# A change to a kernel

A Trainium2 kernel in raw Bass. Each change is traced through the code before it is run; then its result is given, and at the end why.

## The inputs

From the reference program:

~~~python
kernel_name = 'mk_decoder_postln_d1_seqx_r4_29e252'
~~~

The reference program's inputs, by name, type and shape:

~~~text
x: float32 [16, 256, 512]
ctx_2048: float32 [16, 256, 512]
L0_attn_Wq: float32 [512, 512]
L0_attn_bq: float32 [512]
L0_attn_Wk: float32 [512, 512]
L0_attn_bk: float32 [512]
L0_attn_Wv: float32 [512, 512]
L0_attn_bv: float32 [512]
L0_attn_Wo: float32 [512, 512]
L0_attn_bo: float32 [512]
L0_xattn_time_decay: float32 [512]
L0_xattn_time_first: float32 [512]
L0_ffn_W_gate: float32 [16, 512]
L0_ffn_W_qkv: float32 [1536, 512]
~~~

## The kernel

This version passes the check below. Parts that the changes do not touch are left out, as marked.

~~~python
import concourse.bass as bass
from concourse import mybir
from contextlib import ExitStack
NB, S, D = 16, 256, 512
NH, HD = 16, 32
P = 128
CC = D // P
TT = S // P
NG = 4
HG = NH // NG
VW = 2 * HD
SCALE = float(HD) ** -0.5
EPS = 1e-5
MASKED = -1e30
START_MAX = -1e38
NOW_HIGH = 60.0
W_Q, W_K, W_V, W_O, W_FQ, W_FK, W_FV = range(7)
NW = 7
PA_JOBS, PA_Q, PA_K, PA_V, PA_WO = 8, 0, 2, 4, 6
PF_JOBS, PF_X2, PF_Q, PF_K, PF_V = 7, 0, 1, 3, 5
A_JOBS, A_M, A_OT = 8, (0, 1, 3, 5), (2, 4, 6, 7)
F_JOBS, F_KT, F_M = 5, 0, (1, 2, 3, 4)
F_LINKS, F_LINK_K3, F_LINK_PICKED = 25, 12, 15
A_LINKS, W_LINKS = 5, 1
TILES = 3 * NG
W_JOBS, W_X1J, W_YJ, W_X2J, W_GATE, W_GATE_T = 7, 0, 2, 4, 5, 6
CONSTS = 2
def build(nc, x_d, xT_d, ctxT_d, weights_d, gate_d, ch_bias_d, row_bias_d, decay_d, first_d, out_d):
    f32, f32r, bf16 = mybir.dt.float32, mybir.dt.float32r, mybir.dt.bfloat16
    ALU, ACT, AX = mybir.AluOpType, mybir.ActivationFunctionType, mybir.AxisListType
    V, A, T, G = nc.vector, nc.scalar, nc.tensor, nc.gpsimd
    ctx = ExitStack()
    with ctx:
        def sb(name, shape, dt=f32):
            return ctx.enter_context(nc.sbuf_tensor(name, shape, dt))
        def overlaid(name, size, *tensors):
            base = nc.sbuf_base
            sb(name, [P, size // 4])
            return [nc.alloc_sbuf_tensor_at(n, shape, dt, offset=base + at) for n, shape, dt, at in tensors]
        def pb(name):
            return ctx.enter_context(nc.psum_tensor(name, [P, 512], f32))
        def sem(name):
            return ctx.enter_context(nc.semaphore(name))
        w_hi = sb("w_hi", [P, NW, CC, D], f32r)
        w_lo = sb("w_lo", [P, NW, CC, D], f32r)
        gate_hi = sb("gate_hi", [P, CC, NH], f32r)
        gate_lo = sb("gate_lo", [P, CC, NH], f32r)
        q_stack = sb("q_stack", [P, NH, S], f32r)
        HC = CC // 2
        behind = NH * S * 4 * (NG - 1) // NG
# ... lines 51 to 68 left out
        v_f = sb("v_f", [P, TT, HD + 1])
        prob0 = sb("prob0", [P, HG, S])
        prob1, o_ch = overlaid("prob1_region", HG * P * 4, ("prob1", [P, HG, P], f32, 0),
                               ("o_ch", [P, HG // 2, S], f32, 0))
        o_tok = sb("o_tok", [P, TT, HG * HD])
# ... lines 74 to 116 left out
        k3 = sb("k3", [P, TT, 3, HD], f32r)
        pp = pb("pp")
        pt = pb("pt")
        sq = [pb("sq0"), pb("sq1")]
        sk = [pb("sk0"), pb("sk1")]
        po = pb("po")
        pw = pb("pw")
        load_w = [sem(f"load_w{i}") for i in range(4)]
        load_c, load_xr, load_xa = sem("load_c"), sem("load_xr"), sem("load_xa")
        load_v = [sem(f"load_v{i}") for i in range(2)]
        w_split_hi, w_split_lo = sem("w_split_hi"), sem("w_split_lo")
        consts, zero_done = sem("consts"), sem("zero_done")
        xt_hi_ready, xt_ready, xa_ready = sem("xt_hi_ready"), sem("xt_ready"), sem("xa_ready")
        a_job, a_free, f_job, f_free = sem("a_job"), sem("a_free"), sem("f_job"), sem("f_free")
        pa_job, pa_free, pf_job, pf_free = sem("pa_job"), sem("pa_free"), sem("pf_job"), sem("pf_free")
        pa_hi, pf_hi, ot_hi, x2_hi = sem("pa_hi"), sem("pf_hi"), sem("ot_hi"), sem("x2_hi")
        a_sq, a_max, f_sq, f_max = sem("a_sq"), sem("a_max"), sem("f_sq"), sem("f_max")
        a_mhi, f_mhi = sem("a_mhi"), sem("f_mhi")
        a_sk, a_exp, f_sk, f_exp = sem("a_sk"), sem("a_exp"), sem("f_sk"), sem("f_exp")
        a_pv, a_och, f_pv, f_och = sem("a_pv"), sem("a_och"), sem("f_pv"), sem("f_och")
        a_po, a_norm, f_po, f_norm = sem("a_po"), sem("a_norm"), sem("f_po"), sem("f_norm")
        a_stk = [sem(f"a_stk{g}") for g in range(NG)]
        f_stk = [sem(f"f_stk{g}") for g in range(NG)]
        a_mrow = [sem(f"a_mrow{g}") for g in range(NG)]
        f_mrow = [sem(f"f_mrow{g}") for g in range(NG)]
        w_job, w_free = sem("w_job"), sem("w_free")
        w_pp, w_even, w_relu = sem("w_pp"), sem("w_even"), sem("w_relu")
        w_carry, w_first, w_now, w_evr, w_scan = sem("w_carry"), sem("w_first"), sem("w_now"), sem("w_evr"), sem("w_scan")
        w_den, w_rec, w_yr, w_ones = sem("w_den"), sem("w_rec"), sem("w_yr"), sem("w_ones")
        ln_stat = [sem(f"ln_stat{n}") for n in range(3)]
        ln_rstd = [sem(f"ln_rstd{n}") for n in range(3)]
        x1_ready, x2_ready, x3_ready = sem("x1_ready"), sem("x2_ready"), sem("x3_ready")
        g_ready, g_summed = sem("g_ready"), sem("g_summed")
        stored = sem("stored")
        dve_a, dve_w, dve_f, dve_once = sem("dve_a"), sem("dve_w"), sem("dve_f"), sem("dve_once")
        pool_w, pool_once, act_once = sem("pool_w"), sem("pool_once"), sem("act_once")
        pool_ln = [sem(f"pool_ln{n}") for n in range(3)]
        ln_biased = sem("ln_biased")
        def slot(n):
            if n % 4 < 2:
                return xb[:, n % 4, :]
            return (w_y, w_ev)[n % 2][:].rearrange("p c t -> p (c t)")
        def wait(eng, s, value):
            if not isinstance(value, int) or value > 0:
                eng.wait_ge(s, value)
        class Chain:
            def __init__(self, eng, s, per, b):
                self.eng, self.s, self.base, self.per, self.n = eng, s, per * b, per, 0
            def mark(self, ins):
                ins.then_inc(self.s, 1)
                self.n += 1
            def wait(self):
                self.eng.wait_ge(self.s, self.base + self.n)
            def link(self, ins):
                self.mark(ins)
                self.wait()
            def close(self):
                assert self.n == self.per, self.n
        def values_done(b):
            return PA_JOBS * NB if isinstance(b, int) and b == NB else PA_JOBS * b + PA_WO
        block = ctx.enter_context(nc.Block())
        @block.sync
        def _(sp):
            def load_xr_of(b, stk, count):
                for g in range(NG):
                    wait(sp, stk[g], count)
                sp.dma_start(x_raw[:], xT_d[b].rearrange("(c p) t -> p c t", p=P)).then_inc(load_xr, 16)
            def stack(dst, lo, src, g, s):
                sp.dma_start(dst[lo:lo + HD, HG * g:HG * (g + 1), :].bitcast(f32),
                             src[HD * g:HD * (g + 1), :, :].bitcast(f32)).then_inc(s, 16)
            def stack_max(b, g, job, jobs, s_mhi, s_free, mrow):
                wait(sp, s_mhi, NG * b + g + 1)
                for part in range(2):
                    if part:
                        wait(sp, s_free, jobs * b + job[g] + 1)
                    row = 3 * HD + part
                    sp.dma_start(q_stack[row:row + 1, HG * g:HG * (g + 1), :].bitcast(f32),
                                 max_rows[:, part, :].bitcast(f32)).then_inc(mrow[g], 16)
            def load_ctx(b, c):
                if c >= HC:
                    wait(sp, w_den, 2 * (CC * b + c - HC + 1))
                sp.dma_start(w_val[:, c % HC, :], ctxT_d[b, P * c:P * (c + 1)]).then_inc(load_v[c % HC], 16)
            def store(b):
                wait(sp, x3_ready, b + 1)
                sp.dma_start(out_d[b].rearrange("(c p) d -> p c d", p=P), xb[:]).then_inc(stored, 16)
            def q_stacks(b, jobs, job, s_free, groups, s_used, used, stk):
                if jobs is not None:
                    wait(sp, s_free, jobs * b + job + 2)
                for g in groups:
                    if s_used is not None:
                        wait(sp, s_used, used + 3 * (g + 1))
                    for lo, src in ((0, q_hi), (HD, q_hi), (2 * HD, q_lo)):
                        stack(q_stack, lo, src, g, stk[g])
            def k_stacks(b, groups):
                if groups[0] == 0:
# ... lines 212 to 220 left out
            def load_weights(*which):
                for w in which:
                    for n in range(CC * w, CC * (w + 1)):
                        wait(sp, w_split_lo, n - 3)
                        sp.dma_start(slot(n), weights_d[w, n % CC]).then_inc(load_w[n % 4], 16)
            def max_a(b, g):
                stack_max(b, g, A_M, A_JOBS, a_mhi, a_free, a_mrow)
            def max_f(b, g):
                stack_max(b, g, F_M, F_JOBS, f_mhi, f_free, f_mrow)
            def iteration(t, do_a, prev, nxt):
                b = t - 1
                if prev and not (isinstance(t, int) and t < 2):
                    store(t - 2)
                if do_a:
                    max_a(t, 1)
                    if not prev:
                        load_weights(W_FQ)
                    k_stacks(t, range(NG - 1, NG))
                if do_a:
                    max_a(t, 2)
                    if not prev:
                        load_weights(W_FK)
                    wait(sp, x2_ready, t)
                    sp.dma_start(xa[:], x_d[t].rearrange("(c p) d -> p c d", p=P)).then_inc(load_xa, 16)
                if prev:
                    q_stacks(b, PF_JOBS, PF_Q, pf_free, range(NG - 1), a_sk if do_a else None, TILES * t, f_stk)
                if do_a:
                    max_a(t, 3)
                    if not prev:
                        load_weights(W_FV)
                if prev:
                    q_stacks(b, None, None, None, range(NG - 1, NG), a_sk if do_a else None, TILES * t, f_stk)
                if nxt:
                    if prev:
                        load_xr_of(t + 1, f_stk, 48 * t)
                    else:
                        load_xr_of(t + 1, a_stk, 96 * (t + 1))
                if prev:
                    max_f(b, 0)
                    if do_a:
                        wait(sp, dve_f, F_LINKS * b + F_LINK_PICKED)
                if do_a:
                    load_ctx(t, 0)
                    load_ctx(t, 1)
                if prev:
                    max_f(b, 1)
                    max_f(b, 2)
                if nxt:
                    q_stacks(t + 1, PA_JOBS, PA_Q, pa_free, range(NG - 2), f_sk if prev else None, TILES * b, a_stk)
                if prev:
                    max_f(b, 3)
                if nxt:
                    k_stacks(t + 1, range(1))
                if do_a:
                    load_ctx(t, 2)
                    load_ctx(t, 3)
                if nxt:
                    q_stacks(t + 1, None, None, None, range(NG - 2, NG), f_sk if prev else None, TILES * b, a_stk)
                    k_stacks(t + 1, range(1, 2))
                    max_a(t + 1, 0)
                    k_stacks(t + 1, range(2, 3))
            sp.dma_start(ch_bias[:], ch_bias_d).then_inc(load_c, 16)
# ... lines 283 to 290 left out
            load_weights(W_O)
            max_a(0, 0)
            iteration(0, True, False, True)
            iteration(1, True, True, True)
            with sp.Fori(2, NB - 1) as t:
                iteration(t, True, True, True)
            iteration(NB - 1, True, True, False)
            iteration(NB, False, True, False)
            store(NB - 1)
            sp.wait_ge(stored, 16 * NB)
        @block.tensor
        def _(pe):
            def products(out, lhs, rhs, middle=None, at=CC // 2):
                for c in range(CC):
                    if middle is not None and c == at:
                        middle()
                    (lh, ll), (rh, rl) = lhs(c), rhs(c)
                    T.matmul(out, lh, rh, start=(c == 0), stop=False, skip_group_check=True)
                    T.matmul(out, lh, rl, start=False, stop=False, skip_group_check=True)
                    mm = T.matmul(out, ll, rh, start=False, stop=(c == CC - 1), skip_group_check=True)
                return mm
            def weight(w, lo, n):
                return lambda c: (w_hi[:, w, c, lo:lo + n], w_lo[:, w, c, lo:lo + n])
            def tokens(lo, n, hi_t=xt_hi, lo_t=xt_lo):
                return lambda c: (hi_t[:, c, lo:lo + n], lo_t[:, c, lo:lo + n])
            def channels_out(w, pair, middle=None):
                for i in range(2):
                    if middle is not None and i == 1:
                        middle()
                    mm = products(pp[:, S * i:S * (i + 1)], weight(w, P * (2 * pair + i), P), tokens(0, S))
                return mm
            def tokens_out(bank, w, c, hi_t=xt_hi, lo_t=xt_lo, middle=None, at=CC // 2):
                return products(bank[:, 0:D], tokens(P * c, P, hi_t, lo_t), weight(w, 0, D), middle, at)
            def mask(out, tile, heads):
                return T.matmul(out, ident_b[:], tile[:].unsqueeze(1).to_broadcast([P, heads, P]),
                                start=False, stop=True, skip_group_check=True)
            def scores_sq(b, g, tiles, stk, per, key, s_sq, s_max):
                if tiles[0] == 0:
                    pe.wait_ge(stk[g], per * (b + 1))
                for i in tiles:
                    n = 3 * g + i
                    if n >= 2:
                        pe.wait_ge(s_max, TILES * b + n - 1)
                    out = sq[n % 2]
                    if i == 0:
                        for k in range(HG):
                            h = HG * g + k
                            T.matmul(out[:, P * k:P * (k + 1)], q_stack[0:3 * HD, h, 0:P], key(h, 0, P, 3 * HD),
                                     start=(k == 0), stop=False, skip_group_check=True)
                        mm = mask(out[:].rearrange("p (h k) -> p h k", h=HG), mask_qk, HG)
                    else:
                        for k in range(2):
                            h = HG * g + 2 * (i - 1) + k
                            T.matmul(out[:, S * k:S * (k + 1)], q_stack[0:3 * HD, h, P:S], key(h, 0, S, 3 * HD),
                                     start=(k == 0), stop=False, skip_group_check=True)
                        mm = mask(out[:].rearrange("p (h k) -> p h k", h=2)[:, :, P:S], mask_qk, 2)
                    mm.then_inc(s_sq, 1)
            def max_transpose(s_max, count, s_before, before, s_job):
                pe.wait_ge(s_max, count)
                wait(pe, s_before, before)
                T.transpose(pt[0:HG * TT, 0:P], neg_max[:].rearrange("p h c -> p (h c)"),
                            ident[:]).then_inc(s_job, 1)
            def scores_sk(b, g, tiles, mrow, key, s_sk, s_exp, shared):
                if tiles[0] == 0:
                    pe.wait_ge(mrow[g], 32 * (b + 1))
                rows = 3 * HD + 2
                for i in tiles:
                    n = 3 * g + i
                    if n >= 2:
                        pe.wait_ge(s_exp, TILES * b + n - 1)
                    out = sk[n % 2]
                    if shared:
                        h = HG * g + (2 * i if i < 2 else 0)
                        heads, lo, q = (2, 0, slice(0, S)) if i < 2 else (HG, P, slice(P, S))
                        T.matmul(out[:].rearrange("p (h q) -> p h q", h=heads), key(h, lo, P, rows),
                                 q_stack[0:rows, h:h + heads, q], start=True, stop=False, skip_group_check=True)
                    elif i < 2:
                        for k in range(2):
                            h = HG * g + 2 * i + k
                            T.matmul(out[:, S * k:S * (k + 1)], key(h, 0, P, rows), q_stack[0:rows, h, :],
                                     start=(k == 0), stop=False, skip_group_check=True)
                    else:
                        for k in range(HG):
                            h = HG * g + k
                            T.matmul(out[:, P * k:P * (k + 1)], key(h, P, P, rows), q_stack[0:rows, h, P:S],
                                     start=(k == 0), stop=False, skip_group_check=True)
                    if i < 2:
                        mm = mask(out[:].rearrange("p (h q) -> p h q", h=2)[:, :, 0:P], mask_kq, 2)
                    else:
                        mm = mask(out[:].rearrange("p (h q) -> p h q", h=HG), mask_kq, HG)
                    mm.then_inc(s_sk, 1)
            def values(b, g, value, s_exp, s_norm, s_pv):
                if g:
                    pe.wait_ge(s_norm, NG * b + g)
                pe.wait_ge(s_exp, TILES * b + 3 * (g + 1))
                for pair in range(HG // 2):
                    at = S * pair
                    for j in range(2):
                        k = 2 * pair + j
                        T.matmul(po[VW * j:VW * j + HD + 1, at:at + S], value(0, HG * g + k), prob0[:, k, :],
                                 start=True, stop=False, skip_group_check=True)
                    for j in range(2):
                        k = 2 * pair + j
                        mm = T.matmul(po[VW * j:VW * j + HD + 1, at + P:at + S], value(1, HG * g + k), prob1[:, k, :],
                                      start=False, stop=True, skip_group_check=True)
                mm.then_inc(s_pv, 1)
            def turn(b, g, s_och, s_po):
                pe.wait_ge(s_och, NG * b + g + 1)
                for c in range(TT):
                    for pair in range(HG // 2):
                        at = P * (HG // 2 * c + pair)
                        mm = T.transpose(po[:, at:at + P], o_ch[:, pair, P * c:P * (c + 1)], ident[:])
                mm.then_inc(s_po, 1)
            def out_transpose(b, g, s_before, before):
                pe.wait_ge(a_norm, NG * b + g + 1)
                wait(pe, s_before, before)
                for c in range(TT):
                    mm = T.transpose(pt[:, P * c:P * (c + 1)], o_tok[:, c, :], ident[:])
                mm.then_inc(a_job, 1)
            def turn_half(bank, src, half):
                for i in range(HC):
                    for c in range(TT):
                        ch = P * (HC * half + i)
                        mm = T.transpose(bank[:, S * i + P * c:S * i + P * (c + 1)], src[:, c, ch:ch + P], ident[:])
                return mm
            def x1_transpose(b, half):
                pe.wait_ge(x1_ready, b + 1)
                wait(pe, w_free, W_JOBS * b + W_X1J + half)
                turn_half(pw, xa, half).then_inc(w_job, 1)
            def x2_transpose(b):
                pe.wait_ge(x2_ready, b + 1)
                pe.wait_ge(w_free, W_JOBS * b + W_X2J)
                turn_half(pw, xb, 0).then_inc(w_job, 1)
                pe.wait_ge(pa_free, values_done(b + 1))
                turn_half(pp, xb, 1).then_inc(pf_job, 1)
            def y_transpose(b, half):
                pe.wait_ge(w_yr, CC * b + HC * (half + 1))
                pe.wait_ge(w_free, W_JOBS * b + W_YJ + half)
                for c in range(TT):
                    for i in range(HC):
                        at = HC * P * c + P * i
                        mm = T.transpose(pw[:, at:at + P], w_y[:, i, P * c:P * (c + 1)], ident[:])
                mm.then_inc(w_job, 1)
            def key_a(h, lo, n, rows):
                return k_stack[0:rows, h, lo:lo + n]
            def key_f(h, lo, n, rows):
                return kf_stack[0:rows, lo:lo + n]
            def weight_split(b, w):
                if isinstance(b, int) and b == 0:
                    pe.wait_ge(w_split_lo, CC * (w + 1))
            def project_a(b, job, middle=None):
                weight_split(b, (W_Q, W_K, W_V, W_O)[job // 2])
                if job == PA_Q:
                    pe.wait_ge(xt_ready, b + 1)
                if job == PA_WO:
                    wait(pe, pf_free, PF_JOBS * b)
                    pe.wait_ge(a_free, A_JOBS * (b + 1))
                if job != PA_WO:
                    wait(pe, pa_free, PA_JOBS * b + job)
                if job < PA_K:
                    mm = channels_out(W_Q, job - PA_Q)
                elif job < PA_V:
                    mm = channels_out(W_K, job - PA_K)
                elif job < PA_WO:
                    mm = tokens_out(pp, W_V, job - PA_V, middle=middle, at=1 if job == PA_V else CC // 2)
                else:
                    mm = tokens_out(pp, W_O, job - PA_WO, k_hi, k_lo)
                mm.then_inc(pa_job, 1)
            def project_f(b, job, middle=None):
# ... lines 460 to 463 left out
                if job < PF_K:
                    mm = channels_out(W_FQ, job - PF_Q, middle)
                elif job < PF_V:
                    mm = tokens_out(pp, W_FK, job - PF_K)
                else:
                    mm = tokens_out(pp, W_FV, job - PF_V)
                mm.then_inc(pf_job, 1)
            def key_transpose(b, s_before, before):
                pe.wait_ge(dve_f, F_LINKS * b + F_LINK_K3)
                wait(pe, s_before, before)
                for c in range(TT):
                    mm = T.transpose(pt[0:3 * HD, P * c:P * (c + 1)],
                                     k3[:, c, :, :].rearrange("p a d -> p (a d)").bitcast(f32), ident[:])
                mm.then_inc(f_job, 1)
            def gate_logits(b):
                pe.wait_ge(w_free, W_JOBS * b + W_GATE)
                products(pw[0:NH, 0:S], lambda c: (gate_hi[:, c, :], gate_lo[:, c, :]), tokens(0, S)).then_inc(w_job, 1)
            def gate_transpose(b):
                pe.wait_ge(w_free, W_JOBS * b + W_GATE_T)
                for c in range(TT):
                    mm = T.transpose(pw[:, P * c:P * (c + 1)], logit_t[:, P * c:P * (c + 1)], ident[:])
                mm.then_inc(w_job, 1)
            def sq_a(b, g, *tiles):
                scores_sq(b, g, tiles, a_stk, 96, key_a, a_sq, a_max)
            def sq_f(b, g, *tiles):
                scores_sq(b, g, tiles, f_stk, 48, key_f, f_sq, f_max)
            def sk_a(b, g, *tiles):
                scores_sk(b, g, tiles, a_mrow, key_a, a_sk, a_exp, False)
            def sk_f(b, g, *tiles):
                scores_sk(b, g, tiles, f_mrow, key_f, f_sk, f_exp, True)
            def max_a(b, g, s_before=None, before=0):
                if s_before is None:
                    s_before, before = a_free, A_JOBS * b + A_M[g]
                max_transpose(a_max, TILES * b + 3 * (g + 1), s_before, before, a_job)
            def max_f(b, g, s_before=None, before=0):
                if s_before is None:
                    s_before, before = f_free, F_JOBS * b + F_M[g]
                max_transpose(f_max, TILES * b + 3 * (g + 1), s_before, before, f_job)
            def values_a(b, g):
                values(b, g, value_a, a_exp, a_norm, a_pv)
            def values_f(b, g):
                values(b, g, value_f, f_exp, f_norm, f_pv)
            def turn_a(b, g):
                turn(b, g, a_och, a_po)
            def turn_f(b, g):
                turn(b, g, f_och, f_po)
            def iteration(t, do_a, prev, nxt):
                b = t - 1
                a_done = t + 1 if do_a else NB
                if do_a:
                    sq_a(t, 1, 0, 1)
                    sk_a(t, 0, 2)
                    sq_a(t, 1, 2)
                    project_a(t, PA_V + 1, lambda: max_a(t, 1))
                if prev:
                    y_transpose(b, 1)
                if do_a:
                    pe.wait_ge(pa_free, values_done(t))
                    wait(pe, f_norm, NG * b)
                    wait(pe, a_norm, NG * t)
                    values_a(t, 0)
                    sk_a(t, 1, 0, 1)
                    turn_a(t, 0)
                    sq_a(t, 2, 0, 1)
                    sk_a(t, 1, 2)
                if prev:
                    x2_transpose(b)
                if do_a:
                    out_transpose(t, 0, a_free, A_JOBS * t + A_OT[0])
                    sq_a(t, 2, 2)
                    values_a(t, 1)
                    if not prev:
                        max_a(t, 2)
                if prev:
                    project_f(b, PF_Q, (lambda: max_a(t, 2)) if do_a else None)
                if do_a:
                    turn_a(t, 1)
                    sk_a(t, 2, 0, 1)
                    sq_a(t, 3, 0, 1)
                    sk_a(t, 2, 2)
                    out_transpose(t, 1, a_free, A_JOBS * t + A_OT[1])
                if prev:
                    project_f(b, PF_Q + 1)
                if do_a:
                    sq_a(t, 3, 2)
                if prev:
                    gate_logits(b)
                    project_f(b, PF_K)
                    gate_transpose(b)
                if do_a:
                    max_a(t, 3)
                    values_a(t, 2)
                if prev:
# ... lines 557 to 561 left out
                if prev:
                    project_f(b, PF_V)
                    key_transpose(b, a_free, A_JOBS * t + A_OT[2] + 1 if do_a else A_JOBS * NB)
                if do_a:
                    sk_a(t, 3, 2)
                if prev:
                    pe.wait_ge(f_free, F_JOBS * b + F_KT + 1)
                    wait(pe, a_max, TILES * a_done)
                    sq_f(b, 0, 0, 1, 2)
                if do_a:
# ... lines 572 to 577 left out
                if prev:
                    wait(pe, a_exp, TILES * a_done)
                    sk_f(b, 0, 0, 1)
                    sq_f(b, 1, 0, 1)
# ... lines 582 to 586 left out
                if prev:
                    sq_f(b, 1, 2)
                    wait(pe, a_norm, NG * a_done)
                    pe.wait_ge(dve_f, F_LINKS * b + F_LINK_PICKED + 1)
                    if not do_a:
                        max_f(b, 1, a_free, A_JOBS * a_done)
                    values_f(b, 0)
                    if do_a:
                        max_f(b, 1, a_free, A_JOBS * a_done)
                if do_a:
                    project_a(t, PA_WO)
                if prev:
                    turn_f(b, 0)
                    sk_f(b, 1, 0, 1)
                if do_a:
                    project_a(t, PA_WO + 1)
                if prev:
                    sq_f(b, 2, 0, 1)
                    sk_f(b, 1, 2)
                if nxt:
                    project_a(t + 1, PA_Q)
                if prev:
                    sq_f(b, 2, 2)
# ... lines 610 to 643 left out
                if nxt:
                    wait(pe, f_max, TILES * t)
                    wait(pe, a_max, TILES * (t + 1))
                    sq_a(t + 1, 0, 0, 1, 2)
                if prev:
                    turn_f(b, 3)
                if nxt:
                    def between():
                        y_transpose(t, 0)
                        if prev:
                            max_a(t + 1, 0, f_free, F_JOBS * t)
                        else:
                            max_a(t + 1, 0)
                    project_a(t + 1, PA_V, between)
                    if prev:
                        pe.wait_ge(f_exp, TILES * t)
                    else:
                        wait(pe, a_exp, TILES * (t + 1))
                    sk_a(t + 1, 0, 0, 1)
                elif do_a:
                    y_transpose(t, 0)
            def value_a(c, h):
                return v_a[:, c, h, :]
            def value_f(c, h):
                return v_f[:, c, :]
            pe.wait_ge(consts, CONSTS)
# ... lines 670 to 681 left out
        def _(act):
            def split_hi(*which):
                for w in which:
                    for n in range(CC * w, CC * (w + 1)):
                        act.wait_ge(load_w[n % 4], 16 * (n // 4 + 1))
                        A.activation(w_hi[:, w, n % CC, :], slot(n), ACT.Copy).then_inc(w_split_hi, 1)
            def exps(b, g, tiles, s_sk, s_exp):
                for i in tiles:
                    n = 3 * g + i
                    act.wait_ge(s_sk, TILES * b + n + 1)
                    if i < 2:
                        dst = prob0[:, 2 * i:2 * i + 2, :].rearrange("p h q -> p (h q)")
                    else:
                        dst = prob1[:].rearrange("p h q -> p (h q)")
                    A.activation(dst, sk[n % 2][:], ACT.Exp, scale=SCALE).then_inc(s_exp, 1)
            def exps_a(b, g, *tiles):
                exps(b, g, tiles, a_sk, a_exp)
            def exps_f(b, g, *tiles):
                exps(b, g, tiles, f_sk, f_exp)
            def value_copy(b, g, s_pv, s_och):
                act.wait_ge(s_pv, NG * b + g + 1)
                A.activation(o_ch[:].rearrange("p h q -> p (h q)"), po[:], ACT.Copy).then_inc(s_och, 1)
            def copy_a(b, g):
                value_copy(b, g, a_pv, a_och)
            def copy_f(b, g):
                value_copy(b, g, f_pv, f_och)
# ... lines 708 to 714 left out
            def row_hi(b, g, job, jobs, s_job, s_read, read, s_mhi):
                act.wait_ge(s_job, jobs * b + job[g] + 1)
                wait(act, s_read, read)
                A.activation(max_rows[:, 0, :], pt[0:HG * TT, 0:P], ACT.Copy).then_inc(s_mhi, 1)
            def row_hi_a(b, g, s_read=None, read=0):
                if g:
                    s_read, read = a_mrow[g - 1], 32 * (b + 1)
                row_hi(b, g, A_M, A_JOBS, a_job, s_read, read, a_mhi)
            def row_hi_f(b, g, s_read=None, read=0):
                if g:
                    s_read, read = f_mrow[g - 1], 32 * (b + 1)
                row_hi(b, g, F_M, F_JOBS, f_job, s_read, read, f_mhi)
# ... lines 727 to 739 left out
            def now_exps(b, c):
                A.activation(w_d[:, c % HC, :], w_d[:, c % HC, :], ACT.Exp, scale=-1.0, bias=now_high[:, 0:1])\
                    .then_inc(w_now, 1)
            def x_split_hi(b):
                act.wait_ge(load_xr, 16 * (b + 1))
                wait(act, pf_job, PF_JOBS * (b - 1))
                wait(act, pa_job, PA_JOBS * (b - 1) + PA_WO)
                A.activation(xt_hi[:], x_raw[:], ACT.Copy).then_inc(xt_hi_ready, 1)
# ... lines 748 to 756 left out
            def value_out(b, c):
                act.wait_ge(pa_job, PA_JOBS * b + PA_V + c + 1)
                A.activation(v_a[:, c, :, 0:HD], pp[:].rearrange("p (h d) -> p h d", h=NH), ACT.Copy)\
                    .then_inc(pa_free, 1)
            def fq_hi(b, n):
                act.wait_ge(pf_job, PF_JOBS * b + PF_Q + n + 1)
                A.activation(q_hi[:, 2 * n:2 * n + 2, :].rearrange("p c t -> p (c t)"), pp[:], ACT.Copy)\
                    .then_inc(pf_hi, 1)
            def gate_sums(b):
                act.wait_ge(g_ready, b + 1)
                for c in range(TT):
                    e = A.activation(g_exp[:, c, :], logit[:, c, :], ACT.Exp, bias=g_nmax[:, c:c + 1],
                                     accum_out=g_sum[:, c:c + 1])
                e.then_inc(g_summed, 1)
            def third_norm(b):
                act.wait_ge(ln_biased, b + 1)
                for c in range(TT):
                    e = A.activation(xb[:, c, :], xb[:, c, :], ACT.Identity, scale=rstd[:, 2, c:c + 1],
                                     bias=ln_bias[:, c:c + 1])
                e.then_inc(x3_ready, 1)
# ... lines 777 to 886 left out
            def x2_split_hi(b):
                for half, s_job, count, bank in ((0, w_job, W_JOBS * b + W_X2J + 1, pw),
                                                 (1, pf_job, PF_JOBS * b + PF_X2 + 1, pp)):
                    act.wait_ge(s_job, count)
                    A.activation(xt_hi[:, HC * half:HC * (half + 1), :].rearrange("p c t -> p (c t)"), bank[:],
                                 ACT.Copy).then_inc(x2_hi, 1)
# ... lines 893 to 916 left out
        def _(dve):
            def split_lo(*which):
                for w in which:
                    for n in range(CC * w, CC * (w + 1)):
                        dve.wait_ge(w_split_hi, n + 2)
                        V.tensor_tensor(w_lo[:, w, n % CC, :], slot(n), w_hi[:, w, n % CC, :].bitcast(f32),
                                        ALU.subtract).then_inc(w_split_lo, 1)
            def maxima(b, g, tiles, s_sq, s_max):
                for i in tiles:
                    n = 3 * g + i
                    dve.wait_ge(s_sq, TILES * b + n + 1)
                    if i == 0:
                        src, dst = sq[n % 2][:].rearrange("p (h k) -> p h k", h=HG), neg_max[:, :, 0]
# ... lines 930 to 932 left out
                    V.tensor_reduce(dst, src, AX.X, ALU.max, negate=True).then_inc(s_max, 1)
            def rows(b, g, s_mhi, s_free):
                dve.wait_ge(s_mhi, NG * b + g + 1)
                V.tensor_tensor(max_rows[:, 1, :], pt[0:HG * TT, 0:P], max_rows[:, 0, :].bitcast(f32),
                                ALU.subtract).then_inc(s_free, 1)
            def maxima_a(b, g, *tiles):
                maxima(b, g, tiles or (0, 1, 2), a_sq, a_max)
            def maxima_f(b, g, *tiles):
                maxima(b, g, tiles or (0, 1, 2), f_sq, f_max)
            def rows_a(b, g):
                rows(b, g, a_mhi, a_free)
            def rows_f(b, g):
                rows(b, g, f_mhi, f_free)
            def normalise(ch, b, g, s_po, s_norm):
                dve.wait_ge(s_po, NG * b + g + 1)
                o = po[:].rearrange("p (n d) -> p n d", d=VW)
                ch.link(V.reciprocal(o_rec[:], o[:, :, HD]))
                last_op = V.tensor_tensor(o_tok[:].rearrange("p c (h d) -> p (c h) d", h=HG), o[:, :, 0:HD],
                                          o_rec[:].unsqueeze(2).to_broadcast([P, TT * HG, HD]), ALU.mult)
                last_op.then_inc(s_norm, 1)
            def ln_stats(ch, n, buf):
                for c in range(TT):
# ... lines 955 to 960 left out
            def ln_apply(n, b, src, dst, ready):
                dve.wait_ge(ln_rstd[n], b + 1)
                for c in range(TT):
                    i = V.tensor_scalar(dst[:, c, :], src[:, c, :], meanvar[:, n, c, 0:1], rstd[:, n, c:c + 1],
                                        ALU.subtract, ALU.mult)
                i.then_inc(ready, 1)
# ... lines 967 to 986 left out
            def divide(b, c):
                dve.wait_ge(w_den, 2 * (CC * b + c) + 1)
                V.reciprocal(w_key[:, c % HC, :], w_key[:, c % HC, :]).then_inc(w_rec, 1)
            def second_residual(b, half):
                dve.wait_ge(w_job, W_JOBS * b + W_YJ + half + 1)
                cols = slice(HC * P * half, HC * P * (half + 1))
                V.tensor_tensor(xa[:, :, cols], pw[:].rearrange("p (c d) -> p c d", c=TT), xa[:, :, cols],
                                ALU.add).then_inc(w_free, 1)
            def second_stats(ch, b):
                dve.wait_ge(w_free, W_JOBS * b + W_YJ + 2)
                ln_stats(ch, 1, xa)
            def second_norm(b):
                wait(dve, stored, 16 * b)
                ln_apply(1, b, xa, xb, x2_ready)
# ... lines 1001 to 1016 left out
            def fq_lo(b, n):
                dve.wait_ge(pf_hi, 2 * b + n + 1)
                V.tensor_tensor(q_lo[:, 2 * n:2 * n + 2, :].rearrange("p c t -> p (c t)"), pp[:],
                                q_hi[:, 2 * n:2 * n + 2, :].rearrange("p c t -> p (c t)").bitcast(f32),
                                ALU.subtract).then_inc(pf_free, 1)
            def out_lo(b, g):
                dve.wait_ge(ot_hi, NG * b + g + 1)
                V.scalar_tensor_tensor(k_lo[:, g, :], pt[:, 0:S], ch_bias[:, 2, g:g + 1],
                                       k_hi[:, g, :].bitcast(f32), ALU.add, ALU.subtract).then_inc(a_free, 1)
            def normalise_a(ch, b, g):
                if g:
                    dve.wait_ge(a_job, A_JOBS * b + A_OT[g - 1] + 1)
                normalise(ch, b, g, a_po, a_norm)
            def first_residual(b, c):
                if c == 0:
                    dve.wait_ge(xa_ready, b + 1)
                dve.wait_ge(pa_job, PA_JOBS * b + PA_WO + c + 1)
                V.tensor_tensor(xa[:, c, :], pp[:], xa[:, c, :], ALU.add).then_inc(pa_free, 1)
            def first_stats(ch, b):
                dve.wait_ge(pa_free, PA_JOBS * (b + 1))
                ln_stats(ch, 0, xa)
            def gate_out(b):
                dve.wait_ge(w_job, W_JOBS * b + W_GATE + 1)
                V.tensor_copy(logit_t[0:NH, :], pw[0:NH, 0:S]).then_inc(w_free, 1)
# ... lines 1041 to 1056 left out
            def pick(ch, b, job, c, dst):
                dve.wait_ge(pf_job, PF_JOBS * b + job + c + 1)
                V.tensor_tensor(picked, pp[:].rearrange("p (h d) -> p h d", h=NH),
                                g_ind[:, c, :].unsqueeze(2).to_broadcast([P, NH, HD]), ALU.mult).then_inc(pf_free, 1)
                dve.wait_ge(pf_free, PF_JOBS * b + job + c + 1)
                ch.link(V.tensor_reduce(dst[:, c, :], picked.rearrange("p h d -> p d h"), AX.X, ALU.add))
            def pick_key(ch, b, c):
                pick(ch, b, PF_K, c, k_sel)
                ch.link(V.tensor_copy(k3[:, c, 0:3:2, :], k_sel[:, c, :].unsqueeze(1).to_broadcast([P, 2, HD])))
                ch.link(V.tensor_tensor(k3[:, c, 1, :], k_sel[:, c, :], k3[:, c, 0, :].bitcast(f32), ALU.subtract))
            def pick_value(ch, b, c):
                pick(ch, b, PF_V, c, v_sel)
                ch.link(V.tensor_scalar(v_f[:, c, 0:HD], v_sel[:, c, :], g_val[:, c:c + 1], None, ALU.mult))
            def third_residual(ch, b, g):
                normalise(ch, b, g, f_po, f_norm)
                dve.wait_ge(f_norm, NG * b + g + 1)
                cols = slice(P * g, P * (g + 1))
                ch.link(V.tensor_tensor(xb[:, :, cols], xb[:, :, cols], o_tok[:], ALU.add))
# ... lines 1075 to 1232 left out
            V.tensor_scalar(now_cap[:], now_cap[:], -1.0, NOW_HIGH, ALU.mult, ALU.add).then_inc(dve_once, 1)
            for job in range(PA_V):
                qk_lo(0, job)
            split_lo(W_V)
            maxima_a(0, 0)
            rows_a(0, 0)
            iteration(0, True, False, True)
            iteration(1, True, True, True)
            with dve.Fori(2, NB - 1) as t:
                iteration(t, True, True, True)
            iteration(NB - 1, True, True, False)
            iteration(NB, False, True, False)
        @block.gpsimd
        def _(pool):
            def inverse_std(b, n):
                pool.wait_ge(ln_stat[n], b + 1)
                G.tensor_tensor(var_eps[:, n, :], meanvar[:, n, :, 1], eps[:], ALU.add).then_inc(pool_ln[n], 1)
                pool.wait_ge(pool_ln[n], 2 * b + 1 if n == 2 else b + 1)
                G.tensor_tensor(rstd[:, n, :], var_eps[:, n, :], minus_half, ALU.pow).then_inc(ln_rstd[n], 1)
            def third_bias(b):
                G.tensor_tensor(neg_mean, meanvar[:, 2, :, 0], minus_one, ALU.mult).then_inc(pool_ln[2], 1)
                pool.wait_ge(pool_ln[2], 2 * (b + 1))
                pool.wait_ge(ln_rstd[2], b + 1)
                G.tensor_tensor(ln_bias, neg_mean, rstd[:, 2, :], ALU.mult).then_inc(ln_biased, 1)
            def add_bo(b):
                pool.wait_ge(load_xa, 16 * (b + 1))
                for c in range(TT):
                    i = G.tensor_tensor(xa[:, c, :], xa[:, c, :], bo_row[:], ALU.add)
                i.then_inc(xa_ready, 1)
            def x_split_lo(b):
                pool.wait_ge(xt_hi_ready, b + 1)
                G.tensor_tensor(xt_lo[:], x_raw[:], xt_hi[:].bitcast(f32), ALU.subtract).then_inc(xt_ready, 1)
            now, after = slice(1, S + 1), slice(0, S)
            def weighted(b, c):
                i = c % HC
                if c >= HC:
                    pool.wait_ge(w_yr, CC * b + c - HC + 1)
                pool.wait_ge(w_first, CC * b + c + 1)
                pool.wait_ge(load_v[i], 16 * (HC * b + c // HC + 1))
                G.tensor_tensor(w_ev[:, i, :], w_e2[:, i, now], w_val[:, i, :], ALU.mult).then_inc(w_evr, 1)
            def products(b, c):
                i = c % HC
                ch = Chain(pool, pool_w, CC, b)
                ch.n = c
                pool.wait_ge(w_scan, CC * b + c + 1)
                pool.wait_ge(w_now, CC * b + c + 1)
                G.tensor_tensor(w_key[:, i, :], w_e2[:, i, after], w_d[:, i, :], ALU.add).then_inc(w_den, 1)
                ch.mark(G.tensor_tensor(w_ev[:, i, :], w_d[:, i, :], w_val[:, i, :], ALU.mult))
                ch.wait()
                G.tensor_tensor(w_ev[:, i, :], w_max[:, i, after], w_ev[:, i, :], ALU.add).then_inc(w_den, 1)
            def quotient(b, c):
                i = c % HC
                pool.wait_ge(w_den, 2 * (CC * b + c + 1))
                pool.wait_ge(w_rec, CC * b + c + 1)
                wait(pool, w_job, W_JOBS * (b - 1) + W_YJ + 2 if c < HC else W_JOBS * b + W_YJ + 1)
                G.tensor_tensor(w_y[:, i, :], w_ev[:, i, :], w_key[:, i, :], ALU.mult).then_inc(w_yr, 1)
            def ones_back(b):
                pool.wait_ge(w_yr, CC * (b + 1))
                G.tensor_tensor(spare_pool[0:1, :], eps[0:1, 0:1], eps[0:1, 0:1], ALU.add)
                G.memset(k_stack[3 * HD:3 * HD + 2, NH - HG:, :].bitcast(f32), 1.0).then_inc(w_ones, 1)
                pool.wait_ge(w_ones, b + 2)
            G.memset(ident[:], 0.0).then_inc(zero_done, 1)
            G.memset(mask_qk[:], 0.0).then_inc(zero_done, 1)
            G.memset(mask_kq[:], 0.0).then_inc(zero_done, 1)
            G.iota(rank[:], pattern=[[-1, NH]], base=NH, channel_multiplier=0,
                   allow_small_or_imprecise_dtypes=True).then_inc(zero_done, 1)
            pool.wait_ge(zero_done, 4)
            G.affine_select(out=ident[:], in_=ident[:], compare_op=ALU.not_equal, fill=1.0, base=0,
                            pattern=[[-1, P]], channel_multiplier=1).then_inc(pool_once, 1)
            G.affine_select(out=mask_qk[:], in_=mask_qk[:], compare_op=ALU.is_ge, fill=MASKED, base=0,
                            pattern=[[-1, P]], channel_multiplier=1).then_inc(pool_once, 1)
            G.affine_select(out=mask_kq[:], in_=mask_kq[:], compare_op=ALU.is_ge, fill=MASKED, base=0,
                            pattern=[[1, P]], channel_multiplier=-1).then_inc(pool_once, 1)
            pool.wait_ge(pool_once, 3)
            G.tensor_copy(ident_b[:], ident[:]).then_inc(consts, 1)
            pool.wait_ge(consts, CONSTS)
            G.memset(k_stack[3 * HD:3 * HD + 2, NH - HG:, :].bitcast(f32), 1.0).then_inc(w_ones, 1)
            pool.wait_ge(w_ones, 1)
            x_split_lo(0)
            def iteration(t, prev, nxt):
                if prev:
                    inverse_std(t - 1, 1)
                add_bo(t)
                if nxt:
                    x_split_lo(t + 1)
                inverse_std(t, 0)
                weighted(t, 0)
                weighted(t, 1)
                products(t, 0)
                products(t, 1)
                quotient(t, 0)
                weighted(t, 2)
                quotient(t, 1)
                weighted(t, 3)
                products(t, 2)
                products(t, 3)
                if prev:
                    inverse_std(t - 1, 2)
                    third_bias(t - 1)
                quotient(t, 2)
                quotient(t, 3)
                ones_back(t)
            iteration(0, False, True)
            iteration(1, True, True)
            with pool.Fori(2, NB - 1) as t:
                iteration(t, True, True)
            iteration(NB - 1, True, False)
            inverse_std(NB - 1, 1)
            inverse_std(NB - 1, 2)
            third_bias(NB - 1)
def kernel(**inputs):
    import numpy as np
    import concourse.bacc as bacc
    from concourse.bass_utils import run_bass_kernel_spmd as run
    a = {n: np.asarray(v) for n, v in inputs.items()}
    def quadrants(w):
        return w.reshape(NG, CC, HD, -1).transpose(1, 0, 2, 3).reshape(D, -1)
    wqkv = a["L0_ffn_W_qkv"]
    mats = [quadrants(a["L0_attn_Wq"]), quadrants(a["L0_attn_Wk"]), a["L0_attn_Wv"], a["L0_attn_Wo"],
            quadrants(wqkv[0:D]), wqkv[D:2 * D], wqkv[2 * D:3 * D]]
    arrays = {
        "x": a["x"],
        "xT": a["x"].transpose(0, 2, 1),
        "ctxT": a["ctx_2048"].transpose(0, 2, 1),
        "weights": np.stack([m.T.reshape(CC, P, D) for m in mats]),
        "gate": a["L0_ffn_W_gate"].T,
        "ch_bias": np.stack([quadrants(a["L0_attn_bq"].reshape(D, 1)).reshape(CC, P).T,
                             quadrants(a["L0_attn_bk"].reshape(D, 1)).reshape(CC, P).T,
                             a["L0_attn_bv"].reshape(CC, P).T], axis=1),
        "row_bias": np.broadcast_to(a["L0_attn_bo"], (P, D)),
        "decay": a["L0_xattn_time_decay"].reshape(CC, P).T,
        "first": a["L0_xattn_time_first"].reshape(CC, P).T,
    }
    nc = bacc.Bacc("TRN2", target_bir_lowering=False, num_devices=1)
    fed, args = {}, []
    for name, v in arrays.items():
        v = np.ascontiguousarray(v)
        fed[f"in_{name}"] = v
        args.append(nc.dram_tensor(f"in_{name}", v.shape, mybir.dt.from_np(v.dtype), kind="ExternalInput").ap())
    out = nc.dram_tensor("out_y", (NB, S, D), mybir.dt.float32, kind="ExternalOutput").ap()
    build(nc, *args, out)
    return run(nc, [fed], core_ids=[0]).results[0]["out_y"]
~~~

## The check

Each version is built for the chip and then run in the instruction-level simulator with its race detector on. The run must end, and the outputs must be finite and agree with the reference within bounds. A version can fail by a data race, a semaphore race, a deadlock, NaN or inf, wrong values, a read of memory that it has not written, or a refusal by the build. The simulator fills memory that was never written with NaN and refuses most reads of bytes that still belong to an earlier tile.

## Change 1, to the kernel above

~~~diff
--- before.py
+++ after.py
@@ -23,6 +23,7 @@
 F_LINKS, F_LINK_K3, F_LINK_PICKED = 25, 12, 15
 A_LINKS, W_LINKS = 5, 1
 TILES = 3 * NG
+A_CAUSAL, F_CAUSAL = (1, 2, 3), (0, 1)
 W_JOBS, W_X1J, W_YJ, W_X2J, W_GATE, W_GATE_T = 7, 0, 2, 4, 5, 6
 CONSTS = 2
 def build(nc, x_d, xT_d, ctxT_d, weights_d, gate_d, ch_bias_d, row_bias_d, decay_d, first_d, out_d):
@@ -135,6 +136,7 @@
         a_sk, a_exp, f_sk, f_exp = sem("a_sk"), sem("a_exp"), sem("f_sk"), sem("f_exp")
         a_pv, a_och, f_pv, f_och = sem("a_pv"), sem("a_och"), sem("f_pv"), sem("f_och")
         a_po, a_norm, f_po, f_norm = sem("a_po"), sem("a_norm"), sem("f_po"), sem("f_norm")
+        a_zero, f_zero = sem("a_zero"), sem("f_zero")
         a_stk = [sem(f"a_stk{g}") for g in range(NG)]
         f_stk = [sem(f"f_stk{g}") for g in range(NG)]
         a_mrow = [sem(f"a_mrow{g}") for g in range(NG)]
@@ -350,7 +352,7 @@
                 wait(pe, s_before, before)
                 T.transpose(pt[0:HG * TT, 0:P], neg_max[:].rearrange("p h c -> p (h c)"),
                             ident[:]).then_inc(s_job, 1)
-            def scores_sk(b, g, tiles, mrow, key, s_sk, s_exp, shared):
+            def scores_sk(b, g, tiles, mrow, key, s_sk, s_exp, shared, masked):
                 if tiles[0] == 0:
                     pe.wait_ge(mrow[g], 32 * (b + 1))
                 rows = 3 * HD + 2
@@ -362,27 +364,33 @@
                     if shared:
                         h = HG * g + (2 * i if i < 2 else 0)
                         heads, lo, q = (2, 0, slice(0, S)) if i < 2 else (HG, P, slice(P, S))
-                        T.matmul(out[:].rearrange("p (h q) -> p h q", h=heads), key(h, lo, P, rows),
-                                 q_stack[0:rows, h:h + heads, q], start=True, stop=False, skip_group_check=True)
+                        mm = T.matmul(out[:].rearrange("p (h q) -> p h q", h=heads), key(h, lo, P, rows),
+                                      q_stack[0:rows, h:h + heads, q], start=True, stop=not masked,
+                                      skip_group_check=True)
                     elif i < 2:
                         for k in range(2):
                             h = HG * g + 2 * i + k
-                            T.matmul(out[:, S * k:S * (k + 1)], key(h, 0, P, rows), q_stack[0:rows, h, :],
-                                     start=(k == 0), stop=False, skip_group_check=True)
+                            mm = T.matmul(out[:, S * k:S * (k + 1)], key(h, 0, P, rows), q_stack[0:rows, h, :],
+                                          start=(k == 0), stop=not masked and k == 1, skip_group_check=True)
                     else:
                         for k in range(HG):
                             h = HG * g + k
-                            T.matmul(out[:, P * k:P * (k + 1)], key(h, P, P, rows), q_stack[0:rows, h, P:S],
-                                     start=(k == 0), stop=False, skip_group_check=True)
-                    if i < 2:
+                            mm = T.matmul(out[:, P * k:P * (k + 1)], key(h, P, P, rows), q_stack[0:rows, h, P:S],
+                                          start=(k == 0), stop=not masked and k == HG - 1, skip_group_check=True)
+                    if not masked:
+                        pass
+                    elif i < 2:
                         mm = mask(out[:].rearrange("p (h q) -> p h q", h=2)[:, :, 0:P], mask_kq, 2)
                     else:
                         mm = mask(out[:].rearrange("p (h q) -> p h q", h=HG), mask_kq, HG)
                     mm.then_inc(s_sk, 1)
-            def values(b, g, value, s_exp, s_norm, s_pv):
+            def values(b, g, value, s_exp, s_zero, causal, s_norm, s_pv):
                 if g:
                     pe.wait_ge(s_norm, NG * b + g)
-                pe.wait_ge(s_exp, TILES * b + 3 * (g + 1))
+                if g in causal:
+                    pe.wait_ge(s_zero, 3 * (len(causal) * b + causal.index(g) + 1))
+                else:
+                    pe.wait_ge(s_exp, TILES * b + 3 * (g + 1))
                 for pair in range(HG // 2):
                     at = S * pair
                     for j in range(2):
@@ -488,9 +496,9 @@
             def sq_f(b, g, *tiles):
                 scores_sq(b, g, tiles, f_stk, 48, key_f, f_sq, f_max)
             def sk_a(b, g, *tiles):
-                scores_sk(b, g, tiles, a_mrow, key_a, a_sk, a_exp, False)
+                scores_sk(b, g, tiles, a_mrow, key_a, a_sk, a_exp, False, g not in A_CAUSAL)
             def sk_f(b, g, *tiles):
-                scores_sk(b, g, tiles, f_mrow, key_f, f_sk, f_exp, True)
+                scores_sk(b, g, tiles, f_mrow, key_f, f_sk, f_exp, True, g not in F_CAUSAL)
             def max_a(b, g, s_before=None, before=0):
                 if s_before is None:
                     s_before, before = a_free, A_JOBS * b + A_M[g]
@@ -500,9 +508,9 @@
                     s_before, before = f_free, F_JOBS * b + F_M[g]
                 max_transpose(f_max, TILES * b + 3 * (g + 1), s_before, before, f_job)
             def values_a(b, g):
-                values(b, g, value_a, a_exp, a_norm, a_pv)
+                values(b, g, value_a, a_exp, a_zero, A_CAUSAL, a_norm, a_pv)
             def values_f(b, g):
-                values(b, g, value_f, f_exp, f_norm, f_pv)
+                values(b, g, value_f, f_exp, f_zero, F_CAUSAL, f_norm, f_pv)
             def turn_a(b, g):
                 turn(b, g, a_och, a_po)
             def turn_f(b, g):
@@ -1254,6 +1262,19 @@
                 pool.wait_ge(pool_ln[2], 2 * (b + 1))
                 pool.wait_ge(ln_rstd[2], b + 1)
                 G.tensor_tensor(ln_bias, neg_mean, rstd[:, 2, :], ALU.mult).then_inc(ln_biased, 1)
+            def causal_zeros(b, g, s_exp, s_zero, causal):
+                for i in range(3):
+                    pool.wait_ge(s_exp, TILES * b + 3 * g + i + 1)
+                    if i < 2:
+                        part, heads = prob0[:, 2 * i:2 * i + 2, 0:P], 2
+                    else:
+                        part, heads = prob1[:], HG
+                    G.affine_select(out=part, in_=part, compare_op=ALU.is_ge, fill=0.0, base=0,
+                                    pattern=[[0, heads], [1, P]], channel_multiplier=-1).then_inc(s_zero, 1)
+            def zeros_a(b, g):
+                causal_zeros(b, g, a_exp, a_zero, A_CAUSAL)
+            def zeros_f(b, g):
+                causal_zeros(b, g, f_exp, f_zero, F_CAUSAL)
             def add_bo(b):
                 pool.wait_ge(load_xa, 16 * (b + 1))
                 for c in range(TT):
@@ -1312,9 +1333,16 @@
             def iteration(t, prev, nxt):
                 if prev:
                     inverse_std(t - 1, 1)
+                zeros_a(t, 1)
                 add_bo(t)
+                zeros_a(t, 2)
+                zeros_a(t, 3)
+                if prev:
+                    zeros_f(t - 1, 0)
                 if nxt:
                     x_split_lo(t + 1)
+                if prev:
+                    zeros_f(t - 1, 1)
                 inverse_std(t, 0)
                 weighted(t, 0)
                 weighted(t, 1)
@@ -1338,6 +1366,8 @@
                 iteration(t, True, True)
             iteration(NB - 1, True, False)
             inverse_std(NB - 1, 1)
+            zeros_f(NB - 1, 0)
+            zeros_f(NB - 1, 1)
             inverse_std(NB - 1, 2)
             third_bias(NB - 1)
 def kernel(**inputs):
~~~

### Trace

1. Hunks in order.
 - `A_CAUSAL = (1, 2, 3)` and `F_CAUSAL = (0, 1)` are new constants.
 - New semaphores `a_zero` and `f_zero`.
 - `scores_sk` gains `masked`. The mask matmul into `sk[n % 2]` is skipped when it is false, and the last score matmul takes `stop` and the increment.
 - `values` gains `s_zero` and `causal`. The wait on `s_exp` becomes a wait on `s_zero` for causal groups.
 - `sk_a`, `sk_f`, `values_a` and `values_f` pass the new arguments.
 - GpSimd gains `causal_zeros`, three `affine_select` instructions per group in place on `prob0` and `prob1`.
 - The GpSimd `iteration` and its tail place these calls.

2. Scores without the mask: does every path bind `mm`, and do the banks hold sound sums? The shared branch, the `i < 2` branch and the else branch all assign `mm`. In the two-matmul case k=0 has `start=True` and writes columns 0:256. k=1 has `start=False` and writes 256:512. The Trainium skill's PSUM page says that a `first_mm` matmul clears the bits of the whole bank, and a later one without it overwrites where the bit is clear. So k=1 overwrites, and the four-matmul case does the same in 128-column pieces. The mask only added to these values, so dropping it leaves plain scores. `mm.then_inc(s_sk, 1)` still fires once per tile, on the last matmul.

3. Operand legality. `affine_select` runs on GpSimd, which may not touch PSUM. `prob0` comes from `sb`, and `prob1` from `overlaid`, which is SBUF. `prob0[:, 2*i:2*i+2, 0:P]` is [128, 2, 128] against pattern `[[0, 2], [1, 128]]`. `prob1[:]` is [128, 4, 128] against `[[0, 4], [1, 128]]`. Shapes agree. Each core changes only its own partitions in place, so no cross-core read arises.

4. Is the kept triangle the right one? The value is `-partition + q`, kept when >= 0, else 0.0. Partition is the key and the last axis is the query, so key <= query is kept. `mask_kq` was built with the same `[[1, P]]` and `channel_multiplier=-1`. For `prob0` keys are 0..127, and queries 128..255 may see all of them, so only 0:P needs it. For `prob1` both keys and queries begin at 128, so local indices serve.

5. Could the unmasked exponent overflow? The row maximum still comes from masked `sq`, so a future key can give an exponent above 0. The argument is `SCALE` times a difference, with SCALE about 0.177. A difference near 500 would be needed for inf in fp32. Inputs projected from normalised rows should stay well short, though the weights are not printed. Even then the element is selected away, not multiplied. The softmax denominator comes from values with an extra column (`HD + 1`), so it is summed in PE after the zeros.

6. Counts. A groups: GpSimd calls g=1, 2, 3 once per t. `values` waits `3 * (3*b + index + 1)`: t=0 gives 3, 6, 9; t=5 gives 48, 51, 54; t=15 gives 138, 141, 144. Increments made are 9 per iteration, total 144. F groups: `zeros_f(t-1, 0)` and `(t-1, 1)` run at t=1..15, and the tail runs b=15. Waits are 3 and 6 for b=0, 33 and 36 for b=5, 93 and 96 for b=15; the total is 96. All increments of one semaphore come from one queue. GpSimd waits `TILES*b + 3*g + i + 1`: g=1 at t=0 gives 4, 5, 6, matching `exps` tiles n=3..5.

7. Does anything overwrite `prob0` or `prob1` beside the new GpSimd access? The `exps` for group 2 wait on `s_sk` from `sk_a(t, 2, 0, 1)`, which PE issues after `values_a(t, 1)`. That one waited for the zeros, and matmuls complete in program order as the Trainium skill's tensor engine page states. So zeros of g=1 precede the ACT write. `prob1` shares bytes with `o_ch`. `value_copy` waits `s_pv`, incremented by `values`, hence after the zeros. The next `prob1` write follows `turn`, as in `turn_a(t, 1)` before `sk_a(t, 2, 2)`. The issue order for later groups is partly in left-out lines. Their PE reads required the same order before, and the zeros lie before those reads.

8. Does the PE lose an ordering with ACT? It no longer waits `a_exp` in causal groups. GpSimd waited for each of the three counts before its increments, so the edge survives transitively. Reuse of `sk[n % 2]` still has `pe.wait_ge(s_exp, TILES * b + n - 1)`.

9. Deadlock, first position: `inverse_std(t-1, 1)` then `zeros_a(t, 1)`. `values_a(t, 1)` comes after `x2_transpose(b)` on PE, which already needs `x2_ready` and therefore `inverse_std(t-1, 1)`. That instruction needs `y_transpose(b, 1)`, issued before `values_a(t, 0)`. No cycle.

10. Second position: `add_bo(t)` sits before `zeros_a(t, 2)`. It needs `load_xa`. SP issues that after `max_a(t, 2)`, which needs the PE transpose following `values_a(t, 1)`; the g=1 zeros are ahead of `add_bo`. SP also waits `x2_ready, t`, already met by step 9. At t=0 the load also follows `load_weights(W_FK)`, which waits `w_split_lo` up to 20, the whole W_FQ split. Whether ACT and DVE split W_FQ before their work on `values_a(0, 2)` lies in left-out `iteration` lines. This remains the least certain edge.

11. Third position: `zeros_a(t, 3)` and `zeros_f(t-1, 0)` before `x_split_lo(t+1)`. `xt_ready` for t+1 is first needed in `project_a(t + 1, PA_Q)`, after `values_f(b, 0)`. The reverse question: can `zeros_f(t-1, 1)` starve behind `x_split_lo(t+1)`? `x_split_hi` needs `pf_job` at 7*t and `pa_job` at 8*t+6, both issued before `values_f(b, 0)`. PE needs `xt_ready` at `PA_Q`, and no printed line puts `values_f(b, 1)` ahead of it, so `values_f(b, 1)` falls in the left-out stretch after it.

12. Fourth position: `zeros_f(t-1, 1)` before `inverse_std(t, 0)`, whose result DVE needs for x1. Could DVE block on it ahead of `rows_f(b, 1)`? `first_stats` needs `project_a(t, PA_WO + 1)`, which PE issues after `sk_f(b, 1, 0, 1)`, itself waiting `f_mrow[1]`. So `rows_f(b, 1)` is complete by then. `sk_f(b, 1, 2)` needs only `f_exp` of tile 3, and `sq_f(b, 2, 0, 1)` needs group 1 maxima, which `max_f(b, 1, ...)` had already required. ACT's order is left out, but its recurrence work depends on x1, which already came after `inverse_std(t, 0)`.

13. Tail: after `inverse_std(15, 1)` come both `zeros_f(15, ...)`, then `inverse_std(15, 2)`, which needs the third residual of all groups. `values_f(15, 0)` gets its 93 and `values_f(15, 1)` its 96 before that. No cycle.

14. Weighing. Counts, triangle, banks and overlaid bytes agree. The riskiest new access is the in-place GpSimd write of `prob0` and `prob1` between ACT and PE, closed by `pe.wait_ge(s_zero, 3 * (len(causal) * b + causal.index(g) + 1))` and by the group order on PE. The residual risk is a hang at t=0 through unseen split order. The forecast is a pass.

Verdict before the run: it passes the check (chance of passing: 82 in 100).

### Result

The version produced NaN or inf.

~~~text
NonfiniteError: dt.float32@sk1_set:[[512, 128], [1, 512]]_acted has 1 nonfinite elements, 0.00152587890625%
~~~

## Trying a fix

The message names an activation on bank `sk1`, 128 by 512 values, one nonfinite: 1/65536 is its 0.00152587890625%. In `exps` that is `ACT.Exp` on `sk[n % 2][:]`. The change makes `masked` false for causal groups, so future keys reach it less a row maximum taken over allowed keys only. Step 5 saw this overflow and dismissed it: `SCALE` times a difference past about 502 exceeds fp32's exponent limit near 88.7. The check rejects the activation's value before `affine_select` can discard it. The message names neither group nor batch. A repair that keeps the change must bound the exponent without the PE mask. Allowed exponents are at most 0 bar rounding, so ACT can form `Relu(-SCALE * x)` and then `Exp` of its negative. A fixed bias would only shift the limit. The same exposure exists on `sk0` and in both `exps_a` and `exps_f`; all causal tiles get the clamp.

~~~diff
--- before.py
+++ after.py
@@ -138,4 +138,5 @@
         a_po, a_norm, f_po, f_norm = sem("a_po"), sem("a_norm"), sem("f_po"), sem("f_norm")
         a_zero, f_zero = sem("a_zero"), sem("f_zero")
+        a_clamp, f_clamp = sem("a_clamp"), sem("f_clamp")
         a_stk = [sem(f"a_stk{g}") for g in range(NG)]
         f_stk = [sem(f"f_stk{g}") for g in range(NG)]
@@ -694,5 +695,5 @@
                         act.wait_ge(load_w[n % 4], 16 * (n // 4 + 1))
                         A.activation(w_hi[:, w, n % CC, :], slot(n), ACT.Copy).then_inc(w_split_hi, 1)
-            def exps(b, g, tiles, s_sk, s_exp):
+            def exps(b, g, tiles, s_sk, s_exp, s_clamp, causal):
                 for i in tiles:
                     n = 3 * g + i
@@ -702,9 +703,14 @@
                     else:
                         dst = prob1[:].rearrange("p h q -> p (h q)")
-                    A.activation(dst, sk[n % 2][:], ACT.Exp, scale=SCALE).then_inc(s_exp, 1)
+                    if g in causal:
+                        A.activation(dst, sk[n % 2][:], ACT.Relu, scale=-SCALE).then_inc(s_clamp, 1)
+                        act.wait_ge(s_clamp, 3 * (len(causal) * b + causal.index(g)) + i + 1)
+                        A.activation(dst, dst, ACT.Exp, scale=-1.0).then_inc(s_exp, 1)
+                    else:
+                        A.activation(dst, sk[n % 2][:], ACT.Exp, scale=SCALE).then_inc(s_exp, 1)
             def exps_a(b, g, *tiles):
-                exps(b, g, tiles, a_sk, a_exp)
+                exps(b, g, tiles, a_sk, a_exp, a_clamp, A_CAUSAL)
             def exps_f(b, g, *tiles):
-                exps(b, g, tiles, f_sk, f_exp)
+                exps(b, g, tiles, f_sk, f_exp, f_clamp, F_CAUSAL)
             def value_copy(b, g, s_pv, s_och):
                 act.wait_ge(s_pv, NG * b + g + 1)
~~~

`Exp` now receives at most 0 in every causal tile, so it returns at most 1; allowed values change only by rounding at the maximum. The two semaphores count nine and six per batch, each waited on ACT directly after its increment. `s_exp` still follows the last use of the bank. Risks are a left-out direct call of `exps`, an out-of-order tile there, or a hang or race at t=0 that the overflow hid. The printed helpers make a pass likely. Chance of passing: 83 in 100.

The patched version passed the check.

The run confirms that bounding the exponent before `Exp` removes the nonfinite value, and no second fault shows in the simulator; the patched version was not run on a chip. The patch cures the fault and keeps the PE mask off. It adds one more ACT pass and a wait of ACT on itself per causal tile. The run tested the `exps_a` and `exps_f` parts only together.

## Why change 1 failed

The rule comes from the message and the stated check: an inf in an activation's result fails, even where a later instruction erases it. Before the change the `mask` matmul protected `ACT.Exp` in `exps`: it added MASKED = -1e30 before the exponential, so masked positions gave 0.

On a chip (not run) the inf would sit only at masked places, since visible keys are bounded by the maximum up to rounding. If `affine_select` truly selects, the output of the failing version would likely be sound; no printed line shows how it treats inf.

The trace in hindsight. Step 5 visited the right place and closed it wrongly. It assumed "Inputs projected from normalised rows should stay well short, though the weights are not printed". No printed line bounds a future key's score against a maximum that leaves it out. For query 0 the maximum is the score of key 0 alone, which can be strongly negative, while the scores of keys 1..127, which the first two tiles also exponentiate for that query, are free. The A path also takes queries and keys from `xT_d`, with no normalisation in the printed code before the first projections.

Its fallback, "Even then the element is selected away, not multiplied", did not weigh that the stated check lists NaN or inf as a failure of its own. The printed order, `Exp` on ACT before `affine_select` on GpSimd, showed that the inf would exist first. Step 14 then ranked only a hang as residual risk; the patched version ran to its end with the same GpSimd placement. The counts in step 6 recount correctly.

To carry over. When a causal mask moves from before an exponential to after it, check whether the subtracted maximum still covers every element exponentiated; if it excludes masked ones, their exponents need a proven bound or a clamp, because a finite check can see the inf before it is erased.
